# A change to a kernel

A Trainium2 kernel in raw Bass. Each change is traced through the code before it is run; then its result is given, and at the end why.

## The inputs

The reference program's inputs, by name, type and shape:

~~~text
x: float32 [64, 128, 128]
adj: float32 [64, 128, 128]
L0_gnn_widths: float32 [20]
L0_gnn_offsets: float32 [20]
L0_gnn_w_in2f: float32 [128, 128]
L0_gnn_fw1: float32 [20, 128]
L0_gnn_fb1: float32 [128]
L0_gnn_fw2: float32 [128, 128]
L0_gnn_fb2: float32 [128]
L0_gnn_ow1: float32 [128, 128]
L0_gnn_ob1: float32 [128]
L0_gnn_ow2: float32 [128, 128]
L0_gnn_ob2: float32 [128]
L1_gnn_W: float32 [128, 128]
L1_gnn_b: float32 [128]
~~~

## The kernel

This version passes the check below. Parts that the changes do not touch are left out, as marked.

~~~python
import math
from contextlib import ExitStack
import concourse.bass as bass
from concourse import mybir
F32 = mybir.dt.float32
BF16 = mybir.dt.bfloat16
U32 = mybir.dt.uint32
I32 = mybir.dt.int32
ALU = mybir.AluOpType
ACT = mybir.ActivationFunctionType
AX = mybir.AxisListType
B, N, C, R = 64, 128, 128, 20
PAIRS = B // 2
G = 2
TAB = 34
MAIN = 5
SLOTS = G * (MAIN + 1)
GROUPS, PER = SLOTS // 4, 4
RING = 3
UNROLL = 2 * RING
PACKED = 6 * C + 4 + R
CUTOFF = 5.0
LN2 = math.log(2.0)
CLAMP = 40.0
EPS = 1e-5
MAGIC = 1.5 * 2.0 ** 23
COS = [(-1.0) ** k * (math.pi / 10) ** (2 * k) / math.factorial(2 * k) for k in range(7)]
GRAPH_OF = [0, 0, 0, 0, 0, 0, 1, 1, 1, 1, 1, 1]
def build(nc, x, xT, adj, adjT, weights, biases, out):
    ctx = ExitStack()
    with ctx:
        def sb(name, shape, dt=F32):
            return ctx.enter_context(nc.sbuf_tensor(name, shape, dt))
        def pb(name, shape):
            return ctx.enter_context(nc.psum_tensor(name, shape, F32))
        def sem(name):
            return ctx.enter_context(nc.semaphore(name))
# ... lines 38 to 43 left out
        upper = sb("upper", [N, N], BF16)
        ones = sb("ones", [N, N])
# ... lines 46 to 48 left out
        fw1s = packed[:, 5 * C:6 * C]
        FB1, OB1, width_c, noff_c = (packed[:, 6 * C + k:6 * C + k + 1] for k in range(4))
        fw1T = packed[:, 6 * C + 4:6 * C + 4 + R]
        cols = sb("cols", [C, 4])
        FB1L, OB1L, EPSC, coef_c = (cols[:, k:k + 1] for k in range(4))
        rows = sb("rows", [N, 3 * C])
        b2_bc, ob2_bc, bL_bc = (rows[:, k * C:(k + 1) * C] for k in range(3))
# ... lines 56 to 58 left out
        b2_sel = sb("b2_sel", [N, C])
        b2_rows = sb("b2_rows", [N, PER, C], BF16)
        W0_bc = sb("W0_bc", [N, C])
        f0 = sb("f0", [N, 2])
        s0 = sb("s0", [C, 4])
        hsum = sb("hsum", [C, R + 1])
        ADJ = sb("ADJ", [N, UNROLL, G * N])
        XT = sb("XT", [C, RING, G * N])
        KEY = sb("KEY", [N, G, N])
        KEY2 = sb("KEY2", [N, G, N])
        IDX = sb("IDX", [N, G, 16], U32)
        over = sb("over", [N, G, 16 - MAIN])
        cnt = sb("cnt", [N, RING, G], BF16)
        end = sb("end", [N, G])
        SEL = sb("SEL", [N, G, N])
# ... lines 74 to 77 left out
        SV = sb("SV", [N, RING, 2, SLOTS])
        RC = sb("RC", [N, RING, SLOTS])
        VB = sb("VB", [N, SLOTS, 32])
# ... lines 81 to 83 left out
        YT = sb("YT", [N, RING, 2 * G, C + TAB])
        M0 = sb("M0", [N, RING, G * N])
        YW0 = sb("YW0", [N, RING, G, C])
        SQ = sb("SQ", [N, GROUPS * N])
        FT = sb("FT", [N, RING, GROUPS * N])
        negs = sb("negs", [N, G * N])
        news = sb("news", [N, 8])
        flags = sb("flags", [N, 8])
        E = sb("E", [C, PER, GROUPS * N])
        S = sb("S", [C, RING, PER, GROUPS * N])
        P = sb("P", [N, GROUPS, PER * C])
        OH = sb("OH", [N, SLOTS, N])
        AGG = sb("AGG", [C, G * N])
        X = sb("X", [N, RING, G * C])
        XB = sb("XB", [N, RING, G * C])
        HM = sb("HM", [C, G * N])
        L2 = sb("L2", [C, G * N])
        S2 = sb("S2", [C, G * N])
        Z = sb("Z", [N, G * C])
# ... lines 103 to 108 left out
        ADN = sb("ADN", [N, RING, G * N])
# ... lines 110 to 113 left out
        U = sb("U", [N, G * C])
        V = sb("V", [N, G * C])
        Z2 = sb("Z2", [N, G * C])
        OUT = sb("OUT", [N, RING, G * C])
# ... lines 118 to 127 left out
        H = pb("H", [N, PER, 512])
        Wb = [pb(f"Wb{k}", [N, PER * C]) for k in range(2)]
        AG = pb("AG", [N, 512])
        M = pb("M", [N, 512])
        HH = H[:, :, 0:GROUPS * N]
        T1, T2, T3, T4 = (H[:, k, 0:G * N].rearrange("p (g c) -> p g c", g=G) for k in range(4))
        RANK = M[:, 504:506]
        GO = M[:, 0:G * (C + TAB)].rearrange("p (g c) -> p g c", g=G)
        def pair(t):
            return t.rearrange("p (g c) -> p g c", g=G)
# ... lines 138 to 141 left out
        v_c2 = sem("v_c2")
        a_c1 = sem("a_c1")
        a_c2 = sem("a_c2")
        pe_c1 = sem("pe_c1")
        pe_c2 = sem("pe_c2")
        v_setup = sem("v_setup")
# ... lines 148 to 174 left out
        def wait(eng, which, value):
            if not isinstance(value, int) or value > 0:
                eng.wait_ge(which, value)
        block = ctx.enter_context(nc.Block())
        LAG = {"A": 0, "B1": 1, "B2": 2, "C1": 3, "N1": 4, "C2": 4, "N2": 5}
        AHEAD = 2
        def steps(eng, step, lag=LAG["N2"]):
            first = lag + 1
            rolls = (PAIRS - first) // UNROLL
            for t in range(first):
                step(t, t // UNROLL, t % UNROLL)
            with eng.Fori(0, rolls) as q:
                for k in range(UNROLL):
                    c = first + k
                    step(q * UNROLL + c, q + c // UNROLL, c % UNROLL)
            for t in range(first + UNROLL * rolls, PAIRS + lag):
                step(t, t // UNROLL, t % UNROLL)
        def on(t, stage):
            return not isinstance(t, int) or 0 <= t - LAG[stage] < PAIRS
        def w_bank(r, g):
            return (GROUPS * r + g) % 2
        def slot(r, lag=0):
            return (r - lag) % RING
        def turn(cyc, r, lag, ring=RING):
            return cyc * (UNROLL // ring) + (r - lag) // ring, (r - lag) % ring
        def load_a(sp, n, r):
            wait(sp, s["y_mm"], n - 2)
            sp.dma_start(XT[:, slot(r), :], xT[n]).then_inc(loadA[r], 16)
            wait(sp, s["key_ready"], n - 5)
            wait(sp, s["m0_ready"], n - 5)
            wait(sp, s["neg_ready"], n - 5)
            wait(sp, s["a2_mm"], n - 5)
            sp.dma_start(ADJ[:, r, :], adjT[n]).then_inc(loadA[r], 16)
        def load_x(sp, n, r):
            wait(sp, s["xb_ready"], n - 2)
            sp.dma_start(X[:, r, :], x[n]).then_inc(loadX[r], 16)
        def load_d(sp, n, r):
            wait(sp, s["ns_ready"], n - 2)
            sp.dma_start(ADN[:, r, :], adj[n]).then_inc(loadD[r], 16)
        @block.sync
        def _(sp):
            sp.dma_start(ADJ[:, 0, :], adjT[0]).then_inc(loadA[0], 16)
            sp.dma_start(packed[:], weights).then_inc(c_dma, 16)
            sp.dma_start(XT[:, 0, :], xT[0]).then_inc(loadA[0], 16)
            sp.dma_start(rows[:], biases.partition_broadcast(N)).then_inc(c_dma, 16)
            def step(t, cyc, r):
                def has(lag):
                    return not isinstance(t, int) or 0 <= t - lag < PAIRS
                if has(0) and not (isinstance(t, int) and t == 0):
                    load_a(sp, t, r)
                if has(LAG["C1"]):
                    load_x(sp, t - LAG["C1"], slot(r, LAG["C1"]))
                if has(LAG["C2"]):
                    load_d(sp, t - LAG["C2"], slot(r, LAG["C2"]))
                lag = LAG["N2"] + AHEAD
                if has(lag):
                    rr = turn(cyc, r, lag)[1]
                    wait(sp, s["out_ready"], t - lag + 1)
                    sp.dma_start(out[t - lag], OUT[:, rr, :]).then_inc(stored[rr], 16)
            steps(sp, step, LAG["N2"] + AHEAD)
            for r in range(RING):
                sp.wait_ge(stored[r], 16 * ((PAIRS - r + RING - 1) // RING))
            sp.wait_ge(flag_ready, 1)
            general = sp.value_load(flag_i[0:1, 0:1], min_val=0, max_val=1)
            with sp.If(general > 0):
                with sp.Fori(0, PAIRS) as n:
                    sp.dma_start(ADJ[:, 0, :], adjT[n]).then_inc(g_load, 16)
                    sp.dma_start(ADN[:, 0, :], adj[n]).then_inc(g_load, 16)
                    sp.dma_start(XT[:, 0, :], xT[n]).then_inc(g_load, 16)
                    sp.dma_start(X[:, 0, :], x[n]).then_inc(g_load, 16)
                    sp.wait_ge(gs["out_ready"], n + 1)
                    sp.dma_start(out[n], OUT[:, 0, :]).then_inc(g_stored, 16)
                    sp.wait_ge(g_stored, n * 16 + 16)
                    sp.sem_inc(g_pair_done, 1)
                sp.nop()
        POOL_HOT = range(8, 12)
        def one_hot(eng, q, idx, w):
            return eng.tensor_scalar(OH[:, q, :], iota[:], idx, w, ALU.is_equal, ALU.mult)
        @block.gpsimd
        def _(pool):
            nc.gpsimd.iota(iota_i[:], pattern=[[1, N]], base=0, channel_multiplier=0).then_inc(pool_consts, 1)
            nc.gpsimd.iota(part_i[:], pattern=[[1, 1]], base=0, channel_multiplier=1).then_inc(pool_consts, 1)
            pool.wait_ge(c_dma, 32)
            def step(t, cyc, r):
                if on(t, "B2"):
                    wait(pool, scat_mm[2], t - 2)
                if on(t, "C1"):
                    c, rr = turn(cyc, r, 3)
                    wait(pool, loadX[rr], c * 16 + 16)
                    nc.gpsimd.tensor_tensor(pair(XB[:, rr, :]), pair(X[:, rr, :]),
                                            ob2_bc.unsqueeze(1).broadcast_to([N, G, C]), ALU.add).then_inc(s["xb_ready"], 1)
                if on(t, "B2"):
                    rr = slot(r, 2)
                    for q in POOL_HOT:
                        last = one_hot(nc.gpsimd, q, SV[:, rr, 1, q:q + 1], RC[:, rr, q:q + 1])
                    last.then_inc(oh_pool, 1)
                if on(t, "C2"):
                    rr = slot(r, 4)
                    wait(pool, s["v_ready"], t - 3)
                    wait(pool, s["out_ready"], t - 4)
                    nc.gpsimd.tensor_tensor(Z2[:], V[:], X1[:, rr, :], ALU.add).then_inc(s["z2_ready"], 1)
                if on(t, "A"):
                    wait(pool, s["slots_ready"], t + 1)
                    val = SV[:, slot(r), 0, :]
                    nc.gpsimd.tensor_tensor(usq[:], val, val, ALU.mult)
                    nc.gpsimd.tensor_scalar(live[:], val, 0.0, None, ALU.is_gt)
                    nc.gpsimd.drain()
                    nc.gpsimd.tensor_scalar(acc[:], usq[:], COS[6], COS[5], ALU.mult, ALU.add)
                    for k in range(4, -1, -1):
                        nc.gpsimd.drain()
                        nc.gpsimd.tensor_tensor(acc[:], acc[:], usq[:], ALU.mult)
                        nc.gpsimd.drain()
                        nc.gpsimd.tensor_scalar(acc[:], acc[:], 1.0, COS[k], ALU.mult, ALU.add)
                    nc.gpsimd.drain()
                    nc.gpsimd.tensor_tensor(acc[:], acc[:], acc[:], ALU.mult)
                    nc.gpsimd.drain()
                    nc.gpsimd.tensor_tensor(RC[:, slot(r), :], acc[:], live[:], ALU.mult).then_inc(s["rc_ready"], 1)
                    if isinstance(t, int) and t == 0:
                        pool.wait_ge(v_setup, 1)
                    wait(pool, s["agg_mm"], t - 2)
                    wait(pool, s["y_ready"], t + 1)
                    nc.gpsimd.tensor_tensor(YW0[:, slot(r), :, :], YT[:, slot(r), 0:2 * G:2, 0:C],
                                            W0_bc[:].unsqueeze(1).broadcast_to([N, G, C]), ALU.mult).then_inc(s["yw0_ready"], 1)
                    nc.gpsimd.drain()
            steps(pool, step)
        def act_rstd(act, q, value, k0, k1):
            act.wait_ge(q["mv_ready"], value)
            nc.scalar.activation(lnv[:, k0:k1, :], mv[:, k0:k1, :, 1], ACT.Ln, bias=EPSC)
            nc.scalar.drain()
            nc.scalar.activation(rstd[:, k0:k1, :], lnv[:, k0:k1, :], ACT.Exp, scale=-0.5).then_inc(q["rs_ready"], 1)
        def act_norm(act, q, value, k, src, dst, done):
            act.wait_ge(q["shift_ready"], value)
            for g in range(G):
                last = nc.scalar.activation(dst[:, g * C:(g + 1) * C], src[:, g * C:(g + 1) * C], ACT.Identity,
                                            bias=shift[:, k, g:g + 1], scale=rstd[:, k, g:g + 1])
            last.then_inc(done, 1)
        def act_rowsum(act, q, n, rr):
            wait(act, q["rn_ready"], n)
            for g in range(G):
                last = nc.scalar.activation(scrap[:, g * N:(g + 1) * N], ADN[:, rr, g * N:(g + 1) * N], ACT.Identity, accum_out=ns[:, g:g + 1])
            last.then_inc(q["ns_ready"], 1)
        def act_a2(act, q, n):
            act.wait_ge(q["a2_mm"], n + 1)
            nc.scalar.copy(pair(A2[:]), T3).then_inc(q["a2_ready"], 1)
        @block.scalar
        def _(act):
            nc.scalar.preload_act_table_set("natural_log_exp_and_others")
            act.wait_ge(v_c1, 1)
            def w0():
                nc.scalar.activation(f0[:, 0:1], noff_c, ACT.Square)
                nc.scalar.drain()
                nc.scalar.activation(f0[:, 1:2], f0[:, 0:1], ACT.Exp, scale=coef_c).then_inc(a_c1, 1)
                act.wait_ge(v_c2, 1)
                nc.scalar.activation(s0[:, 1:2], s0[:, 0:1], ACT.Exp)
                nc.scalar.drain()
                nc.scalar.activation(s0[:, 2:3], s0[:, 1:2], ACT.Ln, bias=0.5, scale=0.5).then_inc(a_c2, 1)
            def step(t, cyc, r):
                n1, n2 = on(t, "N1"), on(t, "N2")
                if on(t, "C1"):
                    act.wait_ge(s["agg_mm"], t - 2)
                    wait(act, s["ow1_mm"], t - 3)
                    nc.scalar.copy(AGG[:], AG[:, 0:G * N]).then_inc(s["agg_ready"], 1)
                if on(t, "A") or on(t, "C1"):
                    wait(act, s["flags_ready"], t)
                if on(t, "A"):
                    c, ra = turn(cyc, r, 0, UNROLL)
                    act.wait_ge(loadA[ra], c * 32 + 32)
                    nc.scalar.activation(negs[:], ADJ[:, ra, :], ACT.Relu, scale=-1.0,
                                         accum_out=news[:, 0:1]).then_inc(s["neg_ready"], 1)
                if on(t, "C2"):
                    c, rr = turn(cyc, r, 4)
                    act.wait_ge(loadD[rr], c * 16 + 16)
                    act_rowsum(act, s, t - 4, rr)
                if on(t, "A"):
                    act.wait_ge(s["y_mm"], t + 1)
                    wait(act, p_ready[2], t - 2)
                    nc.scalar.copy(YT[:, slot(r), 0:2 * G:2, 0:C], pair(M[:, 0:G * C])).then_inc(s["y_ready"], 1)
                if n1 or n2:
                    act_rstd(act, s, t - 3, 0 if n1 else 1, 2 if n2 else 1)
                if on(t, "B1"):
                    act.wait_ge(s["h_mm"], t)
                    nc.scalar.activation(E[:, 0:2, :], HH[:, 0:2, :], ACT.Exp, bias=FB1)
                    act.wait_ge(s["hb_mm"], t)
                    nc.scalar.activation(E[:, 2:PER, :], HH[:, 2:PER, :], ACT.Exp, bias=FB1).then_inc(s["e_ready"], 1)
                if n1:
                    act_norm(act, s, t - 3, 0, Z, X1[:, slot(r, 4), :], s["x1_ready"])
                if n2:
                    c, rr = turn(cyc, r, 5)
                    if not isinstance(t, int) or t - 5 >= RING:
                        act.wait_ge(stored[rr], c * 16)
                    act_norm(act, s, t - 3, 1, Z2, OUT[:, rr, :], s["out_ready"])
                if on(t, "C1"):
                    act.wait_ge(s["ow1_mm"], t - 2)
                    nc.scalar.activation(pair(L2[:]), T1, ACT.Exp, bias=OB1, accum_out=news[:, 5:6]).then_inc(s["e2_ready"], 1)
                    wait(act, s["ow2_mm"], t - 3)
                    act.wait_ge(s["e2_ready"], t - 2)
                    nc.scalar.activation(S2[:], L2[:], ACT.Ln, bias=0.5, scale=0.5).then_inc(s["s2_ready"], 1)
                if on(t, "C2"):
                    act_a2(act, s, t - 4)
                if on(t, "A"):
                    act.wait_ge(s["gather_mm"], t + 1)
                    nc.scalar.copy(YT[:, slot(r), 1:2 * G:2, :], GO).then_inc(s["yo_ready"], 1)
                if on(t, "B1"):
                    act.wait_ge(s["e_ready"], t)
                    nc.scalar.activation(S[:, slot(r, 1), :, :], E[:], ACT.Ln, bias=0.5, scale=0.5).then_inc(s["s_ready"], 1)
                if on(t, "A"):
                    act.wait_ge(s["slots_ready"], t + 1)
                    wait(act, s["bcast_mm"], t)
                    nc.scalar.copy(VB[:], SV[:, slot(r), 0, :].unsqueeze(2).broadcast_to([N, SLOTS, 32])).then_inc(s["vb_ready"], 1)
                    act.wait_ge(s["bcast_mm"], t + 1)
                    nc.scalar.activation(SQ[:], M[:, 0:GROUPS * N], ACT.Square, bias=noff_c).then_inc(s["sq_ready"], 1)
                    nc.scalar.drain()
                    nc.scalar.activation(FT[:, slot(r), :], SQ[:], ACT.Exp, scale=coef_c).then_inc(s["f_ready"], 1)
                if isinstance(t, int) and t == 0:
                    w0()
            steps(act, step)
            act.wait_ge(flag_ready, 1)
            general = act.value_load(flag_i[0:1, 0:1], min_val=0, max_val=1)
            with act.If(general > 0):
                with act.Fori(0, PAIRS) as n:
                    act.wait_ge(g_load, n * 64 + 64)
                    for g in range(G):
                        act.wait_ge(gs["y_mm"], n * 2 + (g + 1))
                        nc.scalar.copy(YT[:, 0, 0, 0:C], M[:, 0:C]).then_inc(gs["y_ready"], 1)
                        with act.Fori(0, N // PER) as i:
                            m = n * (G * N // PER) + i + g * (N // PER)
                            act.wait_ge(gs["bcast"], m + 1)
                            nc.scalar.activation(SQ[:, 0:N], M[:, 0:N], ACT.Square, bias=noff_c)
                            nc.scalar.drain()
                            nc.scalar.activation(FT[:, 0, 0:N], SQ[:, 0:N], ACT.Exp, scale=coef_c).then_inc(gs["f"], 1)
                            act.wait_ge(gs["hm"], m + 1)
                            nc.scalar.activation(E[:, :, 0:N], E[:, :, 0:N], ACT.Exp)
                            nc.scalar.drain()
                            nc.scalar.activation(E[:, :, 0:N], E[:, :, 0:N], ACT.Ln, bias=0.5, scale=0.5).then_inc(gs["l"], 1)
                    act.wait_ge(gs["hm_ready"], n + 1)
                    nc.scalar.activation(L2[:], HM[:], ACT.Exp)
                    nc.scalar.drain()
                    nc.scalar.activation(L2[:], L2[:], ACT.Ln, bias=0.5, scale=0.5).then_inc(gs["l2_ready"], 1)
                    act_rstd(act, gs, n * 2 + 1, 0, 1)
                    act_norm(act, gs, n * 2 + 1, 0, Z, X1[:, 0, :], gs["x1_ready"])
# ... lines 415 to 418 left out
                act.nop()
        def v_residual(v, q, n, rr):
            v.wait_ge(q["ow2_mm"], n + 1)
            v.wait_ge(q["xb_ready"], n + 1)
            nc.vector.tensor_tensor(pair(Z[:]), T2, pair(XB[:, rr, :]), ALU.add).then_inc(q["z_ready"], 1)
        def v_stats(src, k):
            for g in range(G):
                last = nc.vector.bn_stats(st[:, k, g, :], src[:, g * C:(g + 1) * C])
            return last
        def v_moments(k):
            for g in range(G):
                last = nc.vector.bn_aggr(mv[:, k, g, :], st[:, k, g, :])
            return last
        def v_shift(v, q, value, k0, k1):
            v.wait_ge(q["rs_ready"], value)
            nc.vector.scalar_tensor_tensor(shift[:, k0:k1, :], mv[:, k0:k1, :, 0], -1.0, rstd[:, k0:k1, :],
                                           ALU.mult, ALU.mult).then_inc(q["shift_ready"], 1)
        def v_rn(v, q, n):
            v.wait_ge(q["ns_ready"], n + 1)
            nc.vector.reciprocal(rn[:], ns[:]).then_inc(q["rn_ready"], 1)
        def v_scale(v, q, n):
            v.wait_ge(q["rn_ready"], n + 1)
            v.wait_ge(q["out_mm"], n + 1)
            for g in range(G):
                last = nc.vector.scalar_tensor_tensor(U[:, g * C:(g + 1) * C], T4[:, g, :], rn[:, g:g + 1], bL_bc,
                                                      ALU.mult, ALU.add)
            last.then_inc(q["u_ready"], 1)
        def v_leaky(v, q, n):
            v.wait_ge(q["u_ready"], n + 1)
            nc.vector.scalar_tensor_tensor(V[:], U[:], 0.01, U[:], ALU.mult, ALU.max).then_inc(q["v_ready"], 1)
        @block.vector
        def _(v):
# ... lines 451 to 463 left out
            v.wait_ge(c_dma, 32)
            nc.vector.tensor_scalar(noff_c, noff_c, -1.0, None, ALU.mult)
            nc.vector.tensor_tensor(coef_c, width_c, width_c, ALU.mult)
            nc.vector.drain()
            nc.vector.reciprocal(coef_c, coef_c)
            nc.vector.drain()
            nc.vector.tensor_scalar(coef_c, coef_c, -0.5, None, ALU.mult).then_inc(v_c1, 1)
            def w0():
                nc.vector.tensor_scalar(FB1L, FB1, LN2, None, ALU.subtract)
                nc.vector.tensor_scalar(OB1L, OB1, LN2, None, ALU.subtract)
                nc.vector.tensor_copy(hsum[:, R:R + 1], FB1)
                nc.vector.tensor_copy(hsum[:, 0:R], fw1T)
                nc.vector.drain()
                nc.vector.tensor_reduce(s0[:, 3:4], hsum[:], AX.X, ALU.add, apply_absolute_value=True)
                nc.vector.tensor_copy(b2_hi[:], b2_bc)
                nc.vector.drain()
                nc.vector.tensor_scalar(flags[:, 7:8], s0[:, 3:4], CLAMP, None, ALU.subtract)
                nc.vector.tensor_tensor(b2_res[:], b2_bc, b2_hi[:], ALU.subtract)
                nc.vector.drain()
                nc.vector.tensor_copy(b2_mid[:], b2_res[:])
                nc.vector.drain()
                nc.vector.tensor_tensor(b2_res[:], b2_res[:], b2_mid[:], ALU.subtract)
                nc.vector.tensor_scalar(b2_sel[:], b2_hi[:], ident[:, 0:1], None, ALU.mult)
                nc.vector.drain()
                nc.vector.scalar_tensor_tensor(b2_sel[:], b2_mid[:], ident[:, 1:2], b2_sel[:], ALU.mult, ALU.add)
                nc.vector.drain()
                nc.vector.scalar_tensor_tensor(b2_sel[:], b2_res[:], ident[:, 2:3], b2_sel[:], ALU.mult, ALU.add)
                nc.vector.drain()
                for t in range(PER):
                    nc.vector.tensor_copy(b2_rows[:, t, :], b2_sel[:])
                v.wait_ge(pe_c1, 1)
                nc.vector.tensor_scalar(s0[:, 0:1], AG[:, 0:1], FB1, CLAMP, ALU.add, ALU.min).then_inc(v_c2, 1)
                v.wait_ge(a_c2, 1)
                nc.vector.scalar_tensor_tensor(s0[:, 3:4], AG[:, 0:1], FB1L, s0[:, 2:3], ALU.add, ALU.max)
                nc.vector.drain()
                nc.vector.tensor_scalar(S2[:, 0:N], ones[:], s0[:, 3:4], None, ALU.mult).then_inc(v_c2, 1)
                v.wait_ge(pe_c2, 1)
                nc.vector.tensor_tensor(W0_bc[:], AG[:, 0:C], b2_bc, ALU.add)
                nc.vector.drain().then_inc(v_setup, 1)
            def times_y(t, r, rr, g):
                v.wait_ge(w_mm[g], t - 1)
                wait(v, scat_mm[g], t - 2)
                y = YT[:, rr, :, 0:C]
                if g != 1:
                    y = YT[:, rr, g, 0:C].unsqueeze(1).broadcast_to([N, PER, C])
                nc.vector.tensor_tensor(P[:, g, :].rearrange("p (t c) -> p t c", t=PER),
                                        Wb[w_bank(r, g)][:].rearrange("p (t c) -> p t c", t=PER), y, ALU.mult).then_inc(p_ready[g], 1)
            def hot(rr, q):
                last = one_hot(nc.vector, q, SV[:, rr, 1, q:q + 1], RC[:, rr, q:q + 1])
                if q % PER == PER - 1:
                    last.then_inc(oh_ready[q // PER], 1)
            def step(t, cyc, r):
# ... lines 516 to 522 left out
                    nc.vector.scalar_tensor_tensor(KEY[:], pair(ADJ[:, rd, :]), CUTOFF, pair(ADJ[:, rd, :]),
                                                   ALU.is_lt, ALU.mult).then_inc(s["key_ready"], 1)
                if n1:
                    last = v_stats(Z, 0)
                if n2:
                    v.wait_ge(s["z2_ready"], t - 4)
                    last = v_stats(Z2, 1)
                if n1 or n2:
                    last.then_inc(s["st_ready"], 1)
                if a:
                    v.wait_ge(s["key_ready"], t + 1)
                    wait(v, s["agg_mm"], t - 2)
                    nc.vector.tensor_scalar(M0[:, ra, :], ADJ[:, rd, :], 0.0, None, ALU.is_equal).then_inc(s["m0_ready"], 1)
                    for g in range(G):
                        last = nc.vector.max(tab[:, g, 0:8], KEY[:, g, :])
                    last.then_inc(s["top8_ready"], 1)
                if b2:
                    v.wait_ge(s["rc_ready"], t - 1)
                    wait(v, scat_mm[0], t - 2)
                    if a:
# ... lines 543 to 577 left out
                if a:
                    v.wait_ge(s["top16_ready"], t + 1)
                    nc.vector.tensor_scalar(over[:], tab[:, :, MAIN:16], 0.0, None, ALU.is_gt).then_inc(s["over_ready"], 1)
                if n1 or n2:
                    v_shift(v, s, t - 3, 0 if n1 else 1, 2 if n2 else 1)
                if a:
                    v.wait_ge(s["over_ready"], t + 1)
                    with nc.allow_low_precision(reason="whole numbers up to 11"):
                        nc.vector.tensor_reduce(cnt[:, ra, :], over[:], AX.X, ALU.add).then_inc(s["cnt_ready"], 1)
                if b2:
                    times_y(t, r, rb, 0)
                if a:
                    for g in range(G):
# ... lines 591 to 597 left out
                if a:
                    v.wait_ge(s["rank_mm"], t + 1)
                    nc.vector.tensor_copy(tab[:, :, 32], RANK).then_inc(s["rank_ready"], 1)
                if b2:
                    wait(v, scat_mm[1], t - 2)
# ... lines 603 to 611 left out
                if a:
# ... lines 613 to 616 left out
                                                              ALU.is_lt, ALU.mult)
                    last.then_inc(s["sel_ready"], 1)
                    nc.vector.tensor_scalar(news[:, 3:5], end[:], float(N), None, ALU.subtract).then_inc(s["news_ready"], 1)
                if b2:
                    hot(rb, 6)
                    hot(rb, 7)
                if a:
# ... lines 624 to 628 left out
                if a or c1:
# ... lines 630 to 632 left out
                    if c1:
                        v.wait_ge(s["e2_ready"], t - 2)
                    nc.vector.tensor_tensor(flags[:, 0:6], flags[:, 0:6], news[:, 0:6], ALU.max).then_inc(s["flags_ready"], 1)
                if c2:
                    v_rn(v, s, t - 4)
                if b2:
                    times_y(t, r, rb, 2)
                if a:
                    v.wait_ge(s["yo_ready"], t + 1)
                    nc.vector.tensor_scalar(rel[:], ovt[:, :, 32], part5[:, 0:1], -1.0, ALU.subtract, ALU.mult).then_inc(s["rel_ready"], 1)
                if c1:
                    v_residual(v, s, t - 3, slot(r, 3))
                if a:
                    v.wait_ge(s["rel_ready"], t + 1)
                    nc.vector.tensor_tensor(mask[:], iota[:, 0:16].unsqueeze(1).broadcast_to([N, G, 16]),
# ... lines 648 to 651 left out
                if a:
                    v.wait_ge(s["picked_ready"], t + 1)
                    nc.vector.tensor_reduce(SV[:, ra, :, 5:8:2].rearrange("p k g -> p g k"), picked[:],
                                            AX.X, ALU.add).then_inc(s["slots_ready"], 1)
                if c2:
                    v_scale(v, s, t - 4)
                    wait(v, s["z2_ready"], t - 4)
                    v_leaky(v, s, t - 4)
                if isinstance(t, int) and t == 0:
                    w0()
            steps(v, step)
            nc.vector.drain()
            nc.vector.tensor_scalar(flags[:, 5:6], flags[:, 5:6], math.exp(CLAMP), None, ALU.subtract)
            nc.vector.drain()
            nc.vector.tensor_reduce(flag1[:], flags[:], AX.X, ALU.max)
            nc.vector.drain()
            nc.vector.tensor_scalar(flag2[:], flag1[:], 0.0, None, ALU.is_gt).then_inc(flag_v, 1)
            v.wait_ge(flag_pe, 1)
            nc.vector.tensor_scalar(flag_i[:], M[0:1, 0:1], 0.0, None, ALU.is_gt).then_inc(flag_ready, 1)
            v.wait_ge(flag_ready, 1)
            general = v.value_load(flag_i[0:1, 0:1], min_val=0, max_val=1)
            with v.If(general > 0):
                with v.Fori(0, PAIRS) as n:
# ... lines 675 to 694 left out
                    nc.vector.tensor_tensor(pair(XB[:, 0, :]), pair(X[:, 0, :]),
                                            ob2_bc.unsqueeze(1).broadcast_to([N, G, C]), ALU.add).then_inc(gs["xb_ready"], 1)
                    nc.vector.drain()
                    for g in range(G):
                        with v.Fori(0, N // PER) as i:
# ... lines 700 to 707 left out
                            v.wait_ge(gs["h_mm"], m + 1)
                            nc.vector.tensor_scalar(E[:, :, 0:N], H[:, :, 0:N], FB1, CLAMP, ALU.add, ALU.min).then_inc(gs["hm"], 1)
                            v.wait_ge(gs["l"], m + 1)
                            nc.vector.scalar_tensor_tensor(S[:, 0, :, 0:N], H[:, :, 0:N], FB1L, E[:, :, 0:N],
# ... lines 712 to 724 left out
                    v.wait_ge(gs["l2_ready"], n + 1)
                    nc.vector.scalar_tensor_tensor(pair(S2[:]), T1, OB1L, pair(L2[:]), ALU.add, ALU.max).then_inc(gs["s2_ready"], 1)
                    v_residual(v, gs, n, 0)
                    nc.vector.drain()
# ... lines 729 to 742 left out
                v.nop()
        def mm(o, w, m, start=True, stop=True):
            return nc.tensor.matmul(o, w, m, start=start, stop=stop)
        def pe_ow1(pe, q, n):
            for g in range(G):
                last = mm(T1[:, g, :], ow1s, AGG[:, g * N:(g + 1) * N])
            last.then_inc(q["ow1_mm"], 1)
        def pe_ow2(pe, q, n):
            pe.wait_ge(q["s2_ready"], n + 1)
            for g in range(G):
                last = mm(T2[:, g, :], S2[:, g * N:(g + 1) * N], ow2s)
            last.then_inc(q["ow2_mm"], 1)
        def pe_agg2(pe, q, n, rr, ra):
            pe.wait_ge(q["x1_ready"], n + 1)
            for g in range(G):
                last = mm(T3[:, g, :], X1[:, rr, g * C:(g + 1) * C], ADJ[:, ra, g * N:(g + 1) * N])
            last.then_inc(q["a2_mm"], 1)
        def pe_out(pe, q, n):
            pe.wait_ge(q["a2_ready"], n + 1)
            for g in range(G):
                last = mm(T4[:, g, :], A2[:, g * N:(g + 1) * N], WTs)
            last.then_inc(q["out_mm"], 1)
        def filter_out(rr, g, src, W):
            mm(W, ones_h[:], b2_rows[:].rearrange("p t c -> p (t c)"), stop=False)
            for t in range(PER):
                last = mm(W[:, t * C:(t + 1) * C], src[:, rr, t, g * N:(g + 1) * N], fw2s, start=False, stop=(t == PER - 1))
            return last
        @block.tensor
        def _(pe):
            pe.wait_ge(v_c1, 1)
            def w0():
                pe.wait_ge(a_c1, 1)
                mm(AG[:, 0:1], fw1s[0:R, :], f0[0:R, 1:2]).then_inc(pe_c1, 1)
                pe.wait_ge(v_c2, 2)
                mm(AG[:, 0:C], S2[:, 0:N], fw2s).then_inc(pe_c2, 1)
            def hidden(rr, i0, i1):
                for i in range(i0, i1):
                    last = mm(H[:, i, 0:GROUPS * N], fw1s[32 * i:32 * i + R, :], FT[32 * i:32 * i + R, rr, :])
                return last
            def w_group(t, r, rr, g):
                pe.wait_ge(s["s_ready"], t - 1)
                if g == 2:
                    pe.wait_ge(p_ready[0], t - 1)
                else:
                    wait(pe, p_ready[g + 1], t - 2)
                filter_out(rr, g, S, Wb[w_bank(r, g)][:]).then_inc(w_mm[g], 1)
            def scatter(t, rr, g):
                pe.wait_ge(p_ready[g], t - 1)
                if PER * g + PER - 1 in POOL_HOT:
                    pe.wait_ge(oh_pool, t - 1)
                else:
                    pe.wait_ge(oh_ready[g], t - 1)
                for i in range(PER):
                    q = PER * g + i
                    h = GRAPH_OF[q]
                    if q == MAIN + 1:
                        zeros(t, rr, 0)
                    last = mm(AG[:, h * N:(h + 1) * N], P[:, g, i * C:(i + 1) * C], OH[:, q, :],
                              start=(q in (0, MAIN + 1)), stop=False)
                last.then_inc(scat_mm[g], 1)
            def zeros(t, rr, h):
                return mm(AG[:, h * N:(h + 1) * N], YW0[:, rr, h, :], M0[:, rr, h * N:(h + 1) * N], start=False)
            def step(t, cyc, r):
                r1, r2, r4 = slot(r, 1), slot(r, 2), slot(r, 4)
                if isinstance(t, int) and t == 2:
                    pe.wait_ge(v_setup, 1)
                if on(t, "B2"):
                    w_group(t, r, r2, 0)
                if on(t, "A"):
# ... lines 812 to 816 left out
                    last.then_inc(s["y_mm"], 1)
                wait(pe, s["z_ready"], min(t - 3, PAIRS) if isinstance(t, int) else t - 3)
                wait(pe, s["u_ready"], t - 4)
                if on(t, "B1"):
                    pe.wait_ge(s["f_ready"], t)
                    hidden(r1, 0, 2).then_inc(s["h_mm"], 1)
                if on(t, "B2"):
                    w_group(t, r, r2, 1)
                if on(t, "B1"):
                    hidden(r1, 2, PER).then_inc(s["hb_mm"], 1)
                if on(t, "A"):
                    pe.wait_ge(s["cnt_ready"], t + 1)
                    pe.wait_ge(s["y_ready"], t + 1)
                    mm(RANK, upper[:], cnt[:, slot(r), :]).then_inc(s["rank_mm"], 1)
                if on(t, "B2"):
                    wait(pe, s["agg_ready"], t - 2)
                    scatter(t, r2, 0)
                if on(t, "B1"):
                    pe.wait_ge(s["e_ready"], t)
                if on(t, "C1"):
                    pe.wait_ge(s["agg_ready"], t - 2)
                    pe_ow1(pe, s, t - 3)
                if on(t, "C2"):
                    pe_agg2(pe, s, t - 4, r4, turn(cyc, r, 4, UNROLL)[1])
                if on(t, "B2"):
                    w_group(t, r, r2, 2)
                if on(t, "A"):
                    pe.wait_ge(s["sel_ready"], t + 1)
                    pe.wait_ge(s["rank_ready"], t + 1)
                    for g in range(G):
                        last = mm(GO[:, g, :], SEL[:, g, :], YT[:, slot(r), 2 * g, :])
                    last.then_inc(s["gather_mm"], 1)
                if on(t, "C1"):
                    pe_ow2(pe, s, t - 3)
                if on(t, "C2"):
                    pe_out(pe, s, t - 4)
                if on(t, "B2"):
                    pe.wait_ge(s["yw0_ready"], t - 1)
                    pe.wait_ge(s["m0_ready"], t - 1)
                    scatter(t, r2, 1)
                if on(t, "B2"):
                    scatter(t, r2, 2)
                    zeros(t, r2, 1).then_inc(s["agg_mm"], 1)
                if on(t, "A"):
                    pe.wait_ge(s["yo_ready"], t + 1)
                    pe.wait_ge(s["vb_ready"], t + 1)
                    for g in range(GROUPS):
                        src = VB[:, PER * g:PER * g + PER, :].rearrange("p t r -> p (t r)")
                        last = nc.tensor.transpose(M[:, g * N:(g + 1) * N], src, ident[:])
                    last.then_inc(s["bcast_mm"], 1)
                if isinstance(t, int) and t == 0:
                    w0()
            steps(pe, step)
            pe.wait_ge(flag_v, 1)
            mm(M[0:1, 0:1], flag2[:], ones[:, 0:1]).then_inc(flag_pe, 1)
            pe.wait_ge(flag_ready, 1)
            general = pe.value_load(flag_i[0:1, 0:1], min_val=0, max_val=1)
            with pe.If(general > 0):
                with pe.Fori(0, PAIRS) as n:
                    pe.wait_ge(g_load, n * 64 + 64)
                    for g in range(G):
                        mm(M[:, 0:C], XT[:, 0, g * N:(g + 1) * N], win).then_inc(gs["y_mm"], 1)
                        with pe.Fori(0, N // PER) as i:
                            m = n * (G * N // PER) + i + g * (N // PER)
                            pe.wait_ge(gs["pick"], m + 1)
                            pe.wait_ge(gs["y_ready"], n * 2 + (g + 1))
                            nc.tensor.transpose(M[:, 0:N], g_vb[:].rearrange("p t r -> p (t r)"), ident[:]).then_inc(gs["bcast"], 1)
                            pe.wait_ge(gs["f"], m + 1)
# ... lines 885 to 899 left out
def kernel(**inputs):
# ... lines 901 to 904 left out
    def pairs(a):
        return a.reshape(PAIRS, G, N, N).transpose(0, 2, 1, 3).reshape(PAIRS, N, G * N)
    def col(a):
        return a.reshape(-1, 1)
    given = {k.replace("_gnn", ""): _np.asarray(v) for k, v in inputs.items()}
    x, adj, fw1 = given["x"], given["adj"], given["L0_fw1"]
    def strips(a, fill):
        return _np.pad(a, ((0, 32 - R), (0, 0)), constant_values=fill)[None].repeat(N // 32, 0).reshape(N, a.shape[1])
# ... lines 913 to 925 left out
    for name, a in layouts.items():
        a = _np.ascontiguousarray(a)
        arrays[f"in_{name}"] = a
        args.append(nc.dram_tensor(f"in_{name}", a.shape, _mybir.dt.from_np(a.dtype), kind="ExternalInput").ap())
    args.append(nc.dram_tensor("result", (PAIRS, N, G * C), _mybir.dt.float32, kind="ExternalOutput").ap())
# ... lines 931 to 935 left out
~~~

## The check

Each version is built for the chip and then run in the instruction-level simulator with its race detector on. The run must end, and the outputs must be finite and agree with the reference within bounds. A version can fail by a data race, a semaphore race, a deadlock, NaN or inf, wrong values, a read of memory that it has not written, or a refusal by the build. The simulator fills memory that was never written with NaN and refuses most reads of bytes that still belong to an earlier tile.

## Change 1, to the kernel above

~~~diff
--- before.py
+++ after.py
@@ -62,6 +62,7 @@
         f0 = sb("f0", [N, 2])
         s0 = sb("s0", [C, 4])
         hsum = sb("hsum", [C, R + 1])
+        bound = sb("bound", [C, 1])
         ADJ = sb("ADJ", [N, UNROLL, G * N])
         XT = sb("XT", [C, RING, G * N])
         KEY = sb("KEY", [N, G, N])
@@ -320,10 +321,10 @@
         def _(act):
             nc.scalar.preload_act_table_set("natural_log_exp_and_others")
             act.wait_ge(v_c1, 1)
-            def w0():
-                nc.scalar.activation(f0[:, 0:1], noff_c, ACT.Square)
-                nc.scalar.drain()
-                nc.scalar.activation(f0[:, 1:2], f0[:, 0:1], ACT.Exp, scale=coef_c).then_inc(a_c1, 1)
+            nc.scalar.activation(f0[:, 0:1], noff_c, ACT.Square)
+            nc.scalar.drain()
+            nc.scalar.activation(f0[:, 1:2], f0[:, 0:1], ACT.Exp, scale=coef_c).then_inc(a_c1, 1)
+            def w0_soft():
                 act.wait_ge(v_c2, 1)
                 nc.scalar.activation(s0[:, 1:2], s0[:, 0:1], ACT.Exp)
                 nc.scalar.drain()
@@ -349,6 +350,8 @@
                     act.wait_ge(s["y_mm"], t + 1)
                     wait(act, p_ready[2], t - 2)
                     nc.scalar.copy(YT[:, slot(r), 0:2 * G:2, 0:C], pair(M[:, 0:G * C])).then_inc(s["y_ready"], 1)
+                if isinstance(t, int) and t == 0:
+                    w0_soft()
                 if n1 or n2:
                     act_rstd(act, s, t - 3, 0 if n1 else 1, 2 if n2 else 1)
                 if on(t, "B1"):
@@ -385,8 +388,6 @@
                     nc.scalar.activation(SQ[:], M[:, 0:GROUPS * N], ACT.Square, bias=noff_c).then_inc(s["sq_ready"], 1)
                     nc.scalar.drain()
                     nc.scalar.activation(FT[:, slot(r), :], SQ[:], ACT.Exp, scale=coef_c).then_inc(s["f_ready"], 1)
-                if isinstance(t, int) and t == 0:
-                    w0()
             steps(act, step)
             act.wait_ge(flag_ready, 1)
             general = act.value_load(flag_i[0:1, 0:1], min_val=0, max_val=1)
@@ -464,22 +465,33 @@
             v.wait_ge(c_dma, 32)
             nc.vector.tensor_scalar(noff_c, noff_c, -1.0, None, ALU.mult)
             nc.vector.tensor_tensor(coef_c, width_c, width_c, ALU.mult)
+            nc.vector.tensor_scalar(FB1L, FB1, LN2, None, ALU.subtract)
+            nc.vector.tensor_scalar(OB1L, OB1, LN2, None, ALU.subtract)
             nc.vector.drain()
             nc.vector.reciprocal(coef_c, coef_c)
             nc.vector.drain()
             nc.vector.tensor_scalar(coef_c, coef_c, -0.5, None, ALU.mult).then_inc(v_c1, 1)
-            def w0():
-                nc.vector.tensor_scalar(FB1L, FB1, LN2, None, ALU.subtract)
-                nc.vector.tensor_scalar(OB1L, OB1, LN2, None, ALU.subtract)
+            def w0_hidden():
+                v.wait_ge(pe_c1, 1)
+                nc.vector.tensor_scalar(s0[:, 0:1], AG[:, 0:1], FB1, CLAMP, ALU.add, ALU.min).then_inc(v_c2, 1)
+            def w0_columns():
+                v.wait_ge(a_c2, 1)
+                nc.vector.scalar_tensor_tensor(s0[:, 3:4], AG[:, 0:1], FB1L, s0[:, 2:3], ALU.add, ALU.max)
+                nc.vector.drain()
+                nc.vector.tensor_scalar(S2[:, 0:N], ones[:], s0[:, 3:4], None, ALU.mult).then_inc(v_c2, 1)
+            def w0_rows():
+                v.wait_ge(pe_c2, 1)
+                nc.vector.tensor_tensor(W0_bc[:], AG[:, 0:C], b2_bc, ALU.add)
+                nc.vector.drain().then_inc(v_setup, 1)
+            def bias_rows():
                 nc.vector.tensor_copy(hsum[:, R:R + 1], FB1)
                 nc.vector.tensor_copy(hsum[:, 0:R], fw1T)
-                nc.vector.drain()
-                nc.vector.tensor_reduce(s0[:, 3:4], hsum[:], AX.X, ALU.add, apply_absolute_value=True)
                 nc.vector.tensor_copy(b2_hi[:], b2_bc)
                 nc.vector.drain()
-                nc.vector.tensor_scalar(flags[:, 7:8], s0[:, 3:4], CLAMP, None, ALU.subtract)
+                nc.vector.tensor_reduce(bound[:], hsum[:], AX.X, ALU.add, apply_absolute_value=True)
                 nc.vector.tensor_tensor(b2_res[:], b2_bc, b2_hi[:], ALU.subtract)
                 nc.vector.drain()
+                nc.vector.tensor_scalar(flags[:, 7:8], bound[:], CLAMP, None, ALU.subtract)
                 nc.vector.tensor_copy(b2_mid[:], b2_res[:])
                 nc.vector.drain()
                 nc.vector.tensor_tensor(b2_res[:], b2_res[:], b2_mid[:], ALU.subtract)
@@ -490,16 +502,8 @@
                 nc.vector.scalar_tensor_tensor(b2_sel[:], b2_res[:], ident[:, 2:3], b2_sel[:], ALU.mult, ALU.add)
                 nc.vector.drain()
                 for t in range(PER):
-                    nc.vector.tensor_copy(b2_rows[:, t, :], b2_sel[:])
-                v.wait_ge(pe_c1, 1)
-                nc.vector.tensor_scalar(s0[:, 0:1], AG[:, 0:1], FB1, CLAMP, ALU.add, ALU.min).then_inc(v_c2, 1)
-                v.wait_ge(a_c2, 1)
-                nc.vector.scalar_tensor_tensor(s0[:, 3:4], AG[:, 0:1], FB1L, s0[:, 2:3], ALU.add, ALU.max)
-                nc.vector.drain()
-                nc.vector.tensor_scalar(S2[:, 0:N], ones[:], s0[:, 3:4], None, ALU.mult).then_inc(v_c2, 1)
-                v.wait_ge(pe_c2, 1)
-                nc.vector.tensor_tensor(W0_bc[:], AG[:, 0:C], b2_bc, ALU.add)
-                nc.vector.drain().then_inc(v_setup, 1)
+                    last = nc.vector.tensor_copy(b2_rows[:, t, :], b2_sel[:])
+                last.then_inc(v_setup, 1)
             def times_y(t, r, rr, g):
                 v.wait_ge(w_mm[g], t - 1)
                 wait(v, scat_mm[g], t - 2)
@@ -523,6 +527,7 @@
                     nc.vector.scalar_tensor_tensor(KEY[:], pair(ADJ[:, rd, :]), CUTOFF, pair(ADJ[:, rd, :]),
                                                    ALU.is_lt, ALU.mult).then_inc(s["key_ready"], 1)
                 if n1:
+                    v.wait_ge(s["z_ready"], t - 3)
                     last = v_stats(Z, 0)
                 if n2:
                     v.wait_ge(s["z2_ready"], t - 4)
@@ -536,6 +541,8 @@
                     for g in range(G):
                         last = nc.vector.max(tab[:, g, 0:8], KEY[:, g, :])
                     last.then_inc(s["top8_ready"], 1)
+                if isinstance(t, int) and t == 0:
+                    w0_hidden()
                 if b2:
                     v.wait_ge(s["rc_ready"], t - 1)
                     wait(v, scat_mm[0], t - 2)
@@ -584,6 +591,8 @@
                     v.wait_ge(s["over_ready"], t + 1)
                     with nc.allow_low_precision(reason="whole numbers up to 11"):
                         nc.vector.tensor_reduce(cnt[:, ra, :], over[:], AX.X, ALU.add).then_inc(s["cnt_ready"], 1)
+                if isinstance(t, int) and t == 0:
+                    w0_columns()
                 if b2:
                     times_y(t, r, rb, 0)
                 if a:
@@ -617,6 +626,10 @@
                                                               ALU.is_lt, ALU.mult)
                     last.then_inc(s["sel_ready"], 1)
                     nc.vector.tensor_scalar(news[:, 3:5], end[:], float(N), None, ALU.subtract).then_inc(s["news_ready"], 1)
+                if isinstance(t, int) and t == 0:
+                    w0_rows()
+                if isinstance(t, int) and t == 1:
+                    bias_rows()
                 if b2:
                     hot(rb, 6)
                     hot(rb, 7)
@@ -640,8 +653,6 @@
                 if a:
                     v.wait_ge(s["yo_ready"], t + 1)
                     nc.vector.tensor_scalar(rel[:], ovt[:, :, 32], part5[:, 0:1], -1.0, ALU.subtract, ALU.mult).then_inc(s["rel_ready"], 1)
-                if c1:
-                    v_residual(v, s, t - 3, slot(r, 3))
                 if a:
                     v.wait_ge(s["rel_ready"], t + 1)
                     nc.vector.tensor_tensor(mask[:], iota[:, 0:16].unsqueeze(1).broadcast_to([N, G, 16]),
@@ -653,12 +664,12 @@
                     v.wait_ge(s["picked_ready"], t + 1)
                     nc.vector.tensor_reduce(SV[:, ra, :, 5:8:2].rearrange("p k g -> p g k"), picked[:],
                                             AX.X, ALU.add).then_inc(s["slots_ready"], 1)
+                if c1:
+                    v_residual(v, s, t - 3, slot(r, 3))
                 if c2:
                     v_scale(v, s, t - 4)
                     wait(v, s["z2_ready"], t - 4)
                     v_leaky(v, s, t - 4)
-                if isinstance(t, int) and t == 0:
-                    w0()
             steps(v, step)
             nc.vector.drain()
             nc.vector.tensor_scalar(flags[:, 5:6], flags[:, 5:6], math.exp(CLAMP), None, ALU.subtract)
@@ -770,9 +781,9 @@
         @block.tensor
         def _(pe):
             pe.wait_ge(v_c1, 1)
-            def w0():
-                pe.wait_ge(a_c1, 1)
-                mm(AG[:, 0:1], fw1s[0:R, :], f0[0:R, 1:2]).then_inc(pe_c1, 1)
+            pe.wait_ge(a_c1, 1)
+            mm(AG[:, 0:1], fw1s[0:R, :], f0[0:R, 1:2]).then_inc(pe_c1, 1)
+            def w0_out():
                 pe.wait_ge(v_c2, 2)
                 mm(AG[:, 0:C], S2[:, 0:N], fw2s).then_inc(pe_c2, 1)
             def hidden(rr, i0, i1):
@@ -802,10 +813,15 @@
                 last.then_inc(scat_mm[g], 1)
             def zeros(t, rr, h):
                 return mm(AG[:, h * N:(h + 1) * N], YW0[:, rr, h, :], M0[:, rr, h * N:(h + 1) * N], start=False)
+            def rank(t, r):
+                pe.wait_ge(s["cnt_ready"], t + 1)
+                pe.wait_ge(s["y_ready"], t + 1)
+                mm(RANK, upper[:], cnt[:, slot(r), :]).then_inc(s["rank_mm"], 1)
             def step(t, cyc, r):
+                early = isinstance(t, int) and t < 2
                 r1, r2, r4 = slot(r, 1), slot(r, 2), slot(r, 4)
                 if isinstance(t, int) and t == 2:
-                    pe.wait_ge(v_setup, 1)
+                    pe.wait_ge(v_setup, 2)
                 if on(t, "B2"):
                     w_group(t, r, r2, 0)
                 if on(t, "A"):
@@ -822,41 +838,41 @@
                     hidden(r1, 0, 2).then_inc(s["h_mm"], 1)
                 if on(t, "B2"):
                     w_group(t, r, r2, 1)
+                if on(t, "A") and early:
+                    rank(t, r)
+                if isinstance(t, int) and t == 0:
+                    w0_out()
                 if on(t, "B1"):
                     hidden(r1, 2, PER).then_inc(s["hb_mm"], 1)
-                if on(t, "A"):
-                    pe.wait_ge(s["cnt_ready"], t + 1)
-                    pe.wait_ge(s["y_ready"], t + 1)
-                    mm(RANK, upper[:], cnt[:, slot(r), :]).then_inc(s["rank_mm"], 1)
+                if on(t, "A") and not early:
+                    rank(t, r)
                 if on(t, "B2"):
                     wait(pe, s["agg_ready"], t - 2)
                     scatter(t, r2, 0)
-                if on(t, "B1"):
+                    w_group(t, r, r2, 2)
+                if on(t, "B1") and (on(t, "C1") or on(t, "C2")):
                     pe.wait_ge(s["e_ready"], t)
                 if on(t, "C1"):
                     pe.wait_ge(s["agg_ready"], t - 2)
                     pe_ow1(pe, s, t - 3)
                 if on(t, "C2"):
                     pe_agg2(pe, s, t - 4, r4, turn(cyc, r, 4, UNROLL)[1])
-                if on(t, "B2"):
-                    w_group(t, r, r2, 2)
                 if on(t, "A"):
                     pe.wait_ge(s["sel_ready"], t + 1)
                     pe.wait_ge(s["rank_ready"], t + 1)
                     for g in range(G):
                         last = mm(GO[:, g, :], SEL[:, g, :], YT[:, slot(r), 2 * g, :])
                     last.then_inc(s["gather_mm"], 1)
+                if on(t, "B2"):
+                    pe.wait_ge(s["yw0_ready"], t - 1)
+                    pe.wait_ge(s["m0_ready"], t - 1)
+                    scatter(t, r2, 1)
                 if on(t, "C1"):
                     pe_ow2(pe, s, t - 3)
                 if on(t, "C2"):
                     pe_out(pe, s, t - 4)
                 if on(t, "B2"):
-                    pe.wait_ge(s["yw0_ready"], t - 1)
-                    pe.wait_ge(s["m0_ready"], t - 1)
-                    scatter(t, r2, 1)
-                if on(t, "B2"):
                     scatter(t, r2, 2)
-                    zeros(t, r2, 1).then_inc(s["agg_mm"], 1)
                 if on(t, "A"):
                     pe.wait_ge(s["yo_ready"], t + 1)
                     pe.wait_ge(s["vb_ready"], t + 1)
@@ -864,8 +880,8 @@
                         src = VB[:, PER * g:PER * g + PER, :].rearrange("p t r -> p (t r)")
                         last = nc.tensor.transpose(M[:, g * N:(g + 1) * N], src, ident[:])
                     last.then_inc(s["bcast_mm"], 1)
-                if isinstance(t, int) and t == 0:
-                    w0()
+                if on(t, "B2"):
+                    zeros(t, r2, 1).then_inc(s["agg_mm"], 1)
             steps(pe, step)
             pe.wait_ge(flag_v, 1)
             mm(M[0:1, 0:1], flag2[:], ones[:, 0:1]).then_inc(flag_pe, 1)
~~~

### Trace

1. The hunks in order.
 - New SBUF tensor `bound` [C,1].
 - Scalar: the `f0` Square/Exp pair moves before the steps. The rest becomes `w0_soft`, called at t=0 after the `YT` copy. Touches `s0`, `v_c2`, `a_c1`, `a_c2`.
 - Vector: `FB1L` and `OB1L` move to the preamble. `w0` splits into `w0_hidden`, `w0_columns`, `w0_rows` (all t=0) and `bias_rows` (t=1). `v_setup` is now incremented twice.
 - Vector: a `z_ready` wait before `v_stats(Z, 0)`; `v_residual` moves after `slots_ready`.
 - Tensor: the first AG matmul moves to the preamble; `w0_out` sits mid t=0; `rank` comes earlier for t<2; the wait is `v_setup` >= 2. `w_group` 2 and `scatter` 1 come earlier, `zeros(…,1)` comes after the transposes, and the `e_ready` wait is conditional.

2. `bound`. It is written by `tensor_reduce(bound[:], hsum[:]…)`, after a drain that covers both `hsum` copies. It is read by the `flags[:, 7:8]` instruction after another drain. `s0[:, 3:4]` no longer holds the sum, so the reuse of that column is gone. `flags[:, 7:8]` is disjoint from the per-step `flags[:, 0:6]` maximum, and the final reduce follows `steps` and a drain. The tensor itself is 4 bytes per partition.

3. Preamble. Are the inputs ready for scalar and tensor? Both wait for `v_c1` >= 1. It comes from the last `coef_c` instruction, behind `v.wait_ge(c_dma, 32)` and two drains, so `packed`, `noff_c` and `coef_c` are complete. The tensor engine then waits for `a_c1` >= 1, raised by the Exp that writes `f0[:, 1:2]`, before `mm(AG[:, 0:1], …)`. `FB1L` and `OB1L` are columns 0 and 1 of `cols`; `coef_c` is column 3. They do not overlap, and the drains precede any reader.

4. AG and `s0` at t=0. `w0_hidden` waits `pe_c1` >= 1, reads AG, writes `s0[:, 0:1]` and makes `v_c2` 1. `w0_soft` waits for that and ends with `a_c2`. `w0_columns` waits `a_c2`, reads AG and `s0[:, 2:3]`, drains, writes `S2` and makes `v_c2` 2. `w0_out` waits for 2 before overwriting AG, then raises `pe_c2`; `w0_rows` reads AG after it. No tensor write meets a vector read in that bank. The PSUM page of the Trainium skill makes two engines in one bank and quadrant an error, and here every handover has a semaphore. Both `v_c2` increments come from the vector queue with a dependency between them, so values 1 and 2 are unambiguous.

5. Is `ones` written before its earlier use in `w0_columns`? Its writer is in the lines left out. The gpsimd preamble prints only two iotas, and the printed scalar, sync and tensor starts write no such buffer. That leaves the omitted vector lines ahead of the `c_dma` wait, with many drains before t=0's use. `ident` in `bias_rows` at t=1 is read later than in the old place.

6. Can t=0 lock? Tensor: `y_mm`, `rank(0)` (needs `cnt_ready` 1, `y_ready` 1), `w0_out` (`v_c2` 2), gather, transposes.
 Scalar: negs, `y_mm` 1, `YT` copy, `w0_soft`, then `gather_mm` 1.
 Vector: key, M0, top8, `w0_hidden`, cnt, `w0_columns`, `rank_mm`, sel, `w0_rows`, then `yo_ready`.
 `cnt` comes before `w0_columns`, and `w0_soft` needs only `y_mm` and `v_c2` 1. `w0_rows` sits after `sel_ready`, and its matmul waits only for `v_c2` 2. The gather follows. gpsimd waits `v_setup` 1 late in its step, after `slots_ready`. No cycle forms.

7. `v_setup`. At t=2 the tensor engine waits for 2. The first increment is `w0_rows`' drain, the second the last `b2_rows` copy at t=1, both on the vector queue in order. gpsimd's >= 1 can be met only by the first, which covers `W0_bc`. The last copy carries the increment for four; the vector queue is strict FIFO and each copy starts after the previous pipeline drains. AG's first scatter is also at t=2, after `w0_rows` has read it. Nothing in vector t=1 waits for tensor t=2.

8. Rank at t=1 sits between `hidden(…, 0, 2)` and `hidden(…, 2, PER)`. Scalar waits for `hb_mm` 1 after `y_ready` 2; vector's `cnt` at t=1 needs nothing scalar does after that. The rank therefore completes and `hb_mm` follows.

9. The dropped `e_ready` wait at t=1 and t=2. Could the next hidden matmul overwrite H under scalar's E? At t=2 hidden waits `f_ready` 2. Scalar raises that after its t=1 `S` instruction, which waits `e_ready` 1. So E has been read. T1 and T3 writes begin at t=3 and t=4, where the wait is kept, through t=32, the last B1.

10. `w_group` 2 before `pe_ow1`. At t=2, r=2, groups 0 and 2 use bank 0 and group 1 bank 1. Group 2 waits `p_ready[0]` >= 1, the product that reads bank 0. In the next step, r=3, group 0 uses bank 1 and waits `p_ready[1]`; group 1 uses bank 0 and waits `p_ready[2]`. The move loses no guard.

11. Residual moved later. Middle trip t=10: pair 7. It waits `ow2_mm` 8, raised in tensor step 10 after `pe_agg2`, which waited `x1_ready` 7, so scalar has finished reading the old Z. `v_stats` at t=11 waits `z_ready` 8, exactly pair 7's increment. T2 in H bank 1 is next overwritten by hidden at t=11, behind `z_ready` >= 8. Tail: t=34 writes pair 31, t=35's stats wait 32, and the tensor wait is capped by `min(t - 3, PAIRS)`.

12. Does the new tensor order stall vector? At t=10 `scatter` 1 precedes `pe_ow2`. It needs `p_ready[1]`, `oh_ready[1]` (after `hot(rb, 7)`) and `yw0_ready` 9 from gpsimd step 8. All vector items come before the residual. The transposes need `vb_ready` 11, which needs `slots_ready` 11, now ahead of the residual. gpsimd's `z2` waits `v_ready` 7, but its hot columns for `oh_pool` come before, so `scatter` 2 proceeds.

13. `zeros(…, 1)` after the transposes. It accumulates in AG, while the transposes write M, so their bit clearing does not reach AG. Graph 1's start at q=6 comes after `zeros(…, 0)`, and no later start in AG precedes `zeros(…, 1)`. `YW0` and `M0` rewrites wait `agg_mm`, which the moved instruction still raises. Scalar's AGG copy at t+1 waits for that value, and it has already supplied `vb_ready`.

14. No fault remains. The riskiest access is the late `v_residual` write of Z beside scalar's read; it is closed by `pe.wait_ge(q["x1_ready"], n + 1)` ahead of `ow2_mm`, and the new `z_ready` wait closes the read. The omitted vector lines are the remaining doubt. The forecast is a pass.

Verdict before the run: it passes the check (chance of passing: 86 in 100).

### Result

The version passed the check.

## Why change 1 passed

A near version failed with a data race:

~~~text
RaceCondition: Single-core race (core 0)
READ(Z) without proper synchronization with prior op WRITE(Z) which is DVE instruction #183, but this READ is only synchronized with DVE instructions through #181.
Prior Instruction I-2071 : DVE TensorTensor wait:S[xb_ready]>=1 out=[dt.float32@Z_set:[[256, 128], [1, 256]]] in=[dt.float32@H_set+512:[[2048, 128], [1, 256]], dt.float32@XB_set:[[768, 128], [1, 256]]] op=AluOpType.add  update:S[z_ready]++1
Current Instruction I-2074 : DVE BNStats out=[dt.float32@st_set:[[24, 128], [1, 6]]] in=[dt.float32@Z_set:[[256, 128], [1, 128]]] 
~~~

From that version to this one:

~~~diff
--- before.py
+++ after.py
@@ -528,4 +528,5 @@
                                                    ALU.is_lt, ALU.mult).then_inc(s["key_ready"], 1)
                 if n1:
+                    v.wait_ge(s["z_ready"], t - 3)
                     last = v_stats(Z, 0)
                 if n2:
~~~

The move of `v_residual(v, s, t - 3, slot(r, 3))` behind the `slots_ready` reduce was the riskiest edit: its write of `Z` now lands near `v_stats(Z, 0)` of the next step on the same engine. `v.wait_ge(s["z_ready"], t - 3)` keeps it right. `z_ready` is raised by that write, and the value equals the pair's count.

The near version lacks only this line. Its message names I-2071, the TensorTensor that writes `Z` with `xb_ready` >= 1, so pair 0 at t=3, and I-2074, a BNStats reading `Z`, ordered only through DVE #181 while the write is #183. At t=3 C2 is off, so no `v_scale` or `v_leaky` follows the residual. From t=4 the `u_ready` wait in `v_leaky`, met by a later vector instruction, likely covers the write.

In the passing kernel the residual stood before the `rel_ready` and `picked_ready` waits; the latter, met by a vector instruction issued after the residual, likely ordered it.

The deciding rule is the checker's, shown by the message: issue order on one vector queue does not order a read after a write. The Trainium skill (VectorE: DVE Perf Modes) agrees, reporting stale same-engine reads on trn2 without a semaphore.

The trace in hindsight. The forecast was right. Step 11 decided it: t=11 waits for 8, pair 7's increment, and the tail gives 32 at t=35; both recount correctly. It did not say that the first trip, t=3 to t=4, is where the wait alone orders the read.

Step 7 is false in "each copy starts after the previous pipeline drains": the Trainium skill says a vector instruction that is not held starts earlier. The in-order queue still puts the last copy's increment last.

Step 5 rests on left-out lines for `ones`; the pass shows in the simulator that its writer is in place.

To carry over. When a vector write moves to the end of a pipelined step, check which later semaphore wait ordered it before the next step's read, and test the first trips where the optional stages behind it are off.
